# A change to a kernel

A Trainium2 kernel in Tile for eight cores. Each change is traced through the code before it is run; then its result is given, and at the end why.

## The inputs

From the reference program:

~~~python
kernel_name = 'mk_xattn_ffn_d1_seqx_r8_5b2e82'
~~~

The reference program's inputs, by name, type and shape, before any split over the cores:

~~~text
x: bfloat16 [16, 128, 128]
ctx_1024: bfloat16 [16, 128, 128]
L0_xattn_Wq: bfloat16 [128, 128]
L0_xattn_bq: bfloat16 [128]
L0_xattn_Wk: bfloat16 [128, 128]
L0_xattn_bk: bfloat16 [128]
L0_xattn_Wv: bfloat16 [128, 128]
L0_xattn_bv: bfloat16 [128]
L0_xattn_Wo: bfloat16 [128, 128]
L0_xattn_bo: bfloat16 [128]
L0_ffn_w1: bfloat16 [4, 128, 512]
L0_ffn_b1: bfloat16 [4, 512]
L0_ffn_w2: bfloat16 [4, 512, 128]
L0_ffn_b2: bfloat16 [4, 128]
L0_ffn_wr: bfloat16 [128, 4]
L0_ffn_br: bfloat16 [4]
~~~

## The kernel

This version passes the check below.

~~~python
import numpy as np
import concourse.bass as bass
import concourse.tile as tile
from concourse import mybir
BF = mybir.dt.bfloat16
F32 = mybir.dt.float32
ALU = mybir.AluOpType
ACT = mybir.ActivationFunctionType
AX = mybir.AxisListType
ET = mybir.EngineType
R8 = float(1.0 / np.sqrt(8.0))
EPS = 1e-5
CSH = 0.25
def input_shard_spec():
    sh = (("core_a", "core_b", "hbm"), None, None)
    return {"x": sh, "ctx_1024": sh}
def _bc(ap, axis, n):
    a = ap.unsqueeze(axis)
    shape = list(a.shape)
    shape[axis] = n
    return a.broadcast_to(shape)
def kernel(tc, ins, outs):
    nc = tc.nc
    out = outs[0]
    g = lambda n: ins[n]
    with (
        tc.sbuf_pool(name="sb", bufs=1) as sb,
        tc.psum_pool(name="ps", bufs=2) as ps,
    ):
        with tc.manual_schedule(engines={ET.Activation, ET.DVE, ET.PE, ET.SP, ET.Pool}):
            o_sb = body(tc, nc, g, sb, ps)
        every = [sb.tile([128, 8, 128], BF, name=f"every{b}") for b in range(2)]
        with tc.collective(replica_groups=[list(range(8))], shared_outs=[e[:] for e in every], sems=2) as cc:
            incs = [cc.remote_dma_broadcast_einops(every[b][:], o_sb[b][:], remote_sem=cc.sems[b], repeat="R p f -> S p R f") for b in range(2)]
            for b in range(2):
                cc.wait_inc(cc.sems[b], incs[b], acquire=[every[b][:]])
        for b in range(2):
            nc.sync.dma_start(out=out[:, :, :].rearrange("(r b) s d -> b s r d", b=2)[b], in_=every[b][:])
def body(tc, nc, g, sb, ps):
    V, S, PE, GP = nc.vector, nc.scalar, nc.tensor, nc.gpsimd
    def T(shape, name, dt=BF):
        return sb.tile(shape, dt, name=name)
    def P(tag, name, dt=F32):
        return ps.tile([128, 512 if dt == F32 else 1024], dt, name=name, tag=tag)
    def mm(o, l, r, start=False, stop=True):
        PE.matmul(o, l, r, start=start, stop=stop, skip_group_check=True)
    x_sb, c_sb = T([128, 2, 128], "x_sb"), T([128, 2, 128], "c_sb")
    wq, wk, wv, wo = (T([128, 128], n) for n in ("wq", "wk", "wv", "wo"))
    w1, w2 = T([128, 4, 512], "w1"), T([128, 16, 128], "w2")
    wr = T([128, 4], "wr")
    bqk = T([128, 2], "bqk")
    b1p, b2p, rowp = T([128, 512], "b1p"), T([128, 128], "b2p"), T([128, 264], "rowp")
    bvp, bop, brp = rowp[:, 0:128], rowp[:, 128:256], rowp[:, 256:260]
    D = nc.sync.dma_start
    D(out=wq[:], in_=g("L0_xattn_Wq")[:, :])
    S.dma_start(out=c_sb[:], in_=g("ctx_1024")[:, :, :].rearrange("b s d -> s b d"))
    D(out=x_sb[:], in_=g("x")[:, :, :].rearrange("b s d -> s b d"))
    S.dma_start(out=wk[:], in_=g("L0_xattn_Wk")[:, :])
    D(out=bqk[:, 1:2], in_=g("L0_xattn_bk")[:].unsqueeze(1))
    D(out=bqk[:, 0:1], in_=g("L0_xattn_bq")[:].unsqueeze(1))
    S.preload_act_table_set("natural_log_exp_and_others")
    sh = T([128, 160], "sh")
    ident = sh[:, 15:143]
    blk = T([128, 16], "blk")
    msk = T([128, 16, 32], "msk")
    kte, kto = T([128, 2, 144], "kte"), T([128, 2, 144], "kto")
    row0 = T([128, 128], "row0")
    ee = T([128, 4, 128], "ee")
    gbp = T([128, 16, 128], "gbp")
    nmk = T([128, 4, 4, 4], "nmk")
    one, on4, cen = T([128, 128], "one"), T([128, 128], "on4"), T([128, 128], "cen")
    lg = T([128, 2, 8], "lg", F32)
    mhalf, eps, ve = T([128, 1], "mhalf", F32), T([128, 1], "eps", F32), T([128, 2], "ve", F32)
    V.memset(sh[:], 0.0)
    V.memset(blk[:], 1.0)
    V.memset(msk[:], 0.0)
    V.memset(ee[:], 0.0)
    V.memset(eps[:], EPS)
    V.memset(kte[:], 0.0)
    V.memset(kto[:], 0.0)
    V.memset(rowp[:], 0.0)
    V.memset(row0[:], 0.0)
    V.memset(row0[0:1, :], 1.0)
    GP.affine_select(out=sh[:], in_=sh[:], pattern=[[-1, 160]], compare_op=ALU.not_equal, fill=1.0, base=15, channel_multiplier=1)
    GP.affine_select(out=blk[:], in_=blk[:], pattern=[[-8, 16]], compare_op=ALU.is_ge, fill=0.0, base=0, channel_multiplier=1)
    GP.affine_select(out=blk[:], in_=blk[:], pattern=[[8, 16]], compare_op=ALU.is_ge, fill=0.0, base=7, channel_multiplier=-1)
    GP.affine_select(out=msk[:], in_=msk[:], pattern=[[-1, 16], [0, 32]], compare_op=ALU.is_ge, fill=-1.0e30, base=0, channel_multiplier=1)
    blkq = T([128, 16], "blkq")
    GP.tensor_scalar(out=blkq[:], in0=blk[:], scalar1=bqk[:, 0:1], scalar2=R8, op0=ALU.mult, op1=ALU.mult)
    GP.memset(b1p[:], 0.0)
    GP.affine_select(out=ee[:], in_=ee[:], pattern=[[-1, 4], [0, 128]], compare_op=ALU.not_equal, fill=1.0 / (128 * CSH), base=0, channel_multiplier=1)
    GP.tensor_scalar(out=cen[:], in0=ident, scalar1=-1.0 / 128, scalar2=None, op0=ALU.add)
    GP.memset(mhalf[:], -0.5)
    GP.memset(on4[:], -CSH)
    GP.memset(one[:], 1.0)
    GP.memset(lg[:], -1.0e30)
    GP.memset(b2p[:], 0.0)
    GP.memset(nmk[:], 1.0)
    GP.affine_select(out=nmk[:], in_=nmk[:], pattern=[[1, 4], [0, 4], [-1, 4]], compare_op=ALU.not_equal, fill=0.0, base=0, channel_multiplier=0)
    GP.memset(gbp[:], 0.0)
    D(out=w1[:], in_=g("L0_ffn_w1")[:, :, :].rearrange("e d h -> d e h"))
    D(out=wv[:], in_=g("L0_xattn_Wv")[:, :])
    D(out=bvp[0:1, :], in_=g("L0_xattn_bv")[:].unsqueeze(0))
    D(out=b1p[0:4, :], in_=g("L0_ffn_b1")[:, :])
    D(out=wo[:], in_=g("L0_xattn_Wo")[:, :])
    D(out=bop[0:1, :], in_=g("L0_xattn_bo")[:].unsqueeze(0))
    D(out=w2[:], in_=g("L0_ffn_w2")[:, :, :].rearrange("e (j h) d -> h (e j) d", j=4))
    D(out=wr[:], in_=g("L0_ffn_wr")[:, :])
    D(out=brp[0:1, :], in_=g("L0_ffn_br")[:].unsqueeze(0))
    D(out=b2p[0:4, :], in_=g("L0_ffn_b2")[:, :])
    ws = T([128, 1], "ws", F32)
    wqc = T([128, 128], "wqc")
    V.tensor_reduce(out=ws[:], in_=wq[:], axis=AX.X, op=ALU.add)
    V.scalar_tensor_tensor(out=wqc[:], in0=ws[:].broadcast_to([128, 128]), scalar=-1.0 / 128, in1=wq[:], op0=ALU.mult, op1=ALU.add)
    cT, xT = T([128, 2, 128], "cT"), T([128, 2, 128], "xT")
    wkT, wvT, wqT, woT = (T([128, 128], n) for n in ("wkT", "wvT", "wqT", "woT"))
    st1 = T([128, 2, 6], "st1", F32)
    mv1 = T([128, 2, 2], "mv1", F32)
    ln1 = T([128, 2], "ln1", F32)
    std1, rst1 = T([128, 2], "std1", F32), T([128, 2], "rst1", F32)
    wq_p = P("tr", "wq_p", BF)
    PE.transpose(wq_p[:, 0:128], wqc[:], ident)
    S.copy(wqT[:], wq_p[:, 0:128])
    cT_p = P("tr", "cT_p", BF)
    for b in range(2):
        PE.transpose(cT_p[:, b * 128:(b + 1) * 128], c_sb[:, b, :], ident)
    V.tensor_copy(cT[:].rearrange("p b s -> p (b s)"), cT_p[:, 0:256])
    xT_p = P("o", "xT_p", BF)
    for b in range(2):
        PE.transpose(xT_p[:, b * 128:(b + 1) * 128], x_sb[:, b, :], ident)
    V.tensor_copy(xT[:].rearrange("p b s -> p (b s)"), xT_p[:, 0:256])
    wk_p = P("h", "wk_p", BF)
    PE.transpose(wk_p[:, 0:128], wk[:], ident)
    S.copy(wkT[:], wk_p[:, 0:128])
    q_p, k_p = [P("s", "q_p0"), P("o", "q_p1")], [P("h", "k_p0"), P("s", "k_p1")]
    qT = T([128, 2, 128], "qT")
    mm(q_p[0][:, 0:128], wqT[:], xT[:, 0, :], start=True)
    mm(k_p[0][:, 0:128], wkT[:], cT[:, 0, :], start=True)
    mm(q_p[1][:, 0:128], wqT[:], xT[:, 1, :], start=True)
    mm(k_p[1][:, 0:128], wkT[:], cT[:, 1, :], start=True)
    for b in range(2):
        V.bn_stats(out=st1[:, b, :], in_=x_sb[:, b, :])
    for b in range(2):
        V.bn_aggr(out=mv1[:, b, :], in_=st1[:, b, :])
    V.tensor_scalar(out=qT[:, 0, :], in0=q_p[0][:, 0:128], scalar1=R8, scalar2=None, op0=ALU.mult)
    V.tensor_scalar(out=kte[:, 0, 15:143], in0=k_p[0][:, 0:128], scalar1=bqk[:, 1:2], scalar2=None, op0=ALU.add)
    S.activation(kto[:, 0, 14:142], k_p[0][:, 0:128], ACT.Identity, bias=bqk[:, 1:2])
    S.activation(kte[:, 1, 15:143], k_p[1][:, 0:128], ACT.Identity, bias=bqk[:, 1:2])
    S.mul(qT[:, 1, :], q_p[1][:, 0:128], R8)
    S.activation(kto[:, 1, 14:142], k_p[1][:, 0:128], ACT.Identity, bias=bqk[:, 1:2])
    S.activation(ln1[:], mv1[:, :, 1], ACT.Ln, bias=eps[:])
    S.activation(std1[:], ln1[:], ACT.Exp, scale=0.5)
    S.activation(rst1[:], ln1[:], ACT.Exp, scale=-0.5)
    pr = [T([128, 16, 128], f"pr{b}") for b in range(2)]
    sc = [None, None]
    def qk_mul(b, r, u0, n):
        base = (kte, kto)[r][:, b, 2 * u0:2 * u0 + 128]
        src = bass.AP(tensor=base.tensor, offset=base.offset, ap=[base.ap[0], [2, n], [1, 128]])
        o = pr[b][:].rearrange("p (u r) s -> p r u s", r=2)[:, r, u0:u0 + n, :]
        V.tensor_tensor(out=o, in0=_bc(qT[:, b, :], 1, n), in1=src, op=ALU.mult)
    def qk_mm(b, r, u0, n):
        if sc[b] is None:
            sc[b] = P("s", f"sc{b}")
        for u in range(u0, u0 + n):
            w = 2 * u + r
            mm(sc[b][:, w * 16:w * 16 + 16], pr[b][:, w, :], blk[:], start=(w == 0), stop=False)
    dg = T([128, 2, 128], "dg")
    kb = T([128, 32], "kb")
    kbw = T([128, 2, 256], "kbw")
    v = T([128, 2, 128], "v")
    w1c = T([128, 4, 512], "w1c")
    def w1_mm(e):
        t = P("h", f"w1_p{e}")
        mm(t[:], cen[:], w1[:, e, :], start=True, stop=False)
        mm(t[:], ee[:, e, :], b1p[:])
        return t
    def w1_ev(e, t):
        S.copy(w1c[:, e, :], t[:])
    qk_mul(0, 0, 0, 8)
    qk_mul(0, 1, 0, 4)
    qk_mul(0, 1, 4, 4)
    V.tensor_scalar(out=dg[:, 0, :], in0=ident, scalar1=std1[:, 0:1], scalar2=None, op0=ALU.mult)
    qk_mul(1, 0, 0, 8)
    kb_p = P("tr", "kb_p")
    for b in range(2):
        mm(kb_p[:, b * 16:(b + 1) * 16], kte[:, b, 15:143], blkq[:], start=True)
    S.copy(kb[:], kb_p[:, 0:32])
    kbw_p = P("h", "kbw_p")
    mm(kbw_p[:], ident, msk[:].rearrange("p w c -> p (w c)"), start=True, stop=False)
    qk_mm(0, 0, 0, 8)
    for w in range(16):
        mm(kbw_p[:, w * 32:(w + 1) * 32], sh[:, w:w + 128], kb[:], stop=(w == 15))
    S.copy(kbw[:].rearrange("p b (w h) -> p w b h", h=16), kbw_p[:].rearrange("p (w b h) -> p w b h", b=2, h=16))
    qk_mm(0, 1, 0, 4)
    wv_p = P("tr", "wv_p", BF)
    PE.transpose(wv_p[:, 0:128], wv[:], ident)
    S.copy(wvT[:].rearrange("p (d h) -> p h d", d=8), wv_p[:, 0:128].rearrange("p (h d) -> p h d", d=8))
    t0 = w1_mm(0)
    qk_mm(0, 1, 4, 4)
    mm(sc[0][:, 0:256], dg[:, 0, :], kbw[:, 0, :], stop=False)
    v_p = P("tr", "v_p")
    for b in range(2):
        mm(v_p[:, b * 128:(b + 1) * 128], row0[:], bvp.rearrange("o (h d) -> o d h", d=8), start=True, stop=False)
        mm(v_p[:, b * 128:(b + 1) * 128], cT[:, b, :], wvT[:])
    S.copy(v[:].rearrange("p b c -> p (b c)"), v_p[:, 0:256])
    t1 = w1_mm(1)
    qk_mm(1, 0, 0, 8)
    nm = T([128, 2, 16], "nm")
    a = [T([128, 16, 16], f"a{b}") for b in range(2)]
    ash = [T([128, 16, 16], f"ash{b}") for b in range(2)]
    def maxes(b):
        V.tensor_reduce(out=nm[:, b, :], in_=sc[b][:, 0:256].rearrange("p (w h) -> p h w", w=16), axis=AX.X, op=ALU.max, negate=True)
        mm(sc[b][:, 0:256], ident, _bc(nm[:, b, :], 1, 16))
        S.activation(a[b][:].rearrange("p w h -> p (w h)"), sc[b][:, 0:256], ACT.Exp, scale=rst1[:, b:b + 1])
    def shifts(b):
        for h in range(2):
            ap_ = P("tr", f"ash_p{b}{h}")
            for w in range(8 * h, 8 * h + 8):
                c = (w - 8 * h) * 16
                mm(ap_[:, c:c + 16], sh[:, 30 - w:158 - w], a[b][:, w, :], start=(c == 0), stop=(c == 112))
            S.copy(ash[b][:, 8 * h:8 * h + 8, :].rearrange("p w h -> p (w h)"), ap_[:, 0:128])
    sm_p = [None, None]
    def sums(b):
        sm_p[b] = P("tr", f"sm{b}")
        for w in range(16):
            mm(sm_p[b][:, 0:16], ident, a[b][:, w, :], start=(w == 0), stop=(w == 15))
    maxes(0)
    w1_ev(0, t0)
    qk_mul(1, 1, 0, 4)
    qk_mm(1, 1, 0, 4)
    qk_mul(1, 1, 4, 4)
    V.tensor_scalar(out=dg[:, 1, :], in0=ident, scalar1=std1[:, 1:2], scalar2=None, op0=ALU.mult)
    qk_mm(1, 1, 4, 4)
    mm(sc[1][:, 0:256], dg[:, 1, :], kbw[:, 1, :], stop=False)
    shifts(0)
    maxes(1)
    w1_ev(1, t1)
    pv = [T([128, 16, 128], f"pv{b}") for b in range(2)]
    o_p = [None, None]
    def av(b, w0, n):
        if o_p[b] is None:
            o_p[b] = P("o", f"o_p{b}")
        V.tensor_tensor(
            out=pv[b][:, w0:w0 + n, :].rearrange("p w (d h) -> p w d h", h=16),
            in0=_bc(v[:, b, :].rearrange("p (d h) -> p d h", h=16), 1, n),
            in1=_bc(ash[b][:, w0:w0 + n, :], 2, 8), op=ALU.mult)
    def av_mm(b, w0, n):
        for w in range(w0, w0 + n):
            mm(o_p[b][:, 0:128], sh[:, w:w + 128], pv[b][:, w, :], start=(w == 0), stop=(w == 15))
    rc = T([128, 2, 16], "rc", F32)
    on = T([128, 2, 128], "on")
    oT = T([128, 2, 128], "oT")
    x2_p = [None, None]
    st2, mv2, rst2 = T([128, 2, 6], "st2", F32), T([128, 2, 2], "mv2", F32), T([128, 2], "rst2", F32)
    x2 = T([128, 2, 128], "x2", F32)
    xn2, xT2 = T([128, 2, 128], "xn2"), T([128, 2, 128], "xT2")
    def norm(b):
        V.reciprocal(rc[:, b, :], sm_p[b][:, 0:16])
        V.tensor_tensor(
            out=on[:, b, :].rearrange("p (h d) -> p d h", h=16),
            in0=o_p[b][:, 0:128].rearrange("p (d h) -> p d h", h=16),
            in1=_bc(rc[:, b, :], 1, 8), op=ALU.mult)
    def o_tr(b):
        t = P("tr", f"oT_p{b}", BF)
        PE.transpose(t[:, 0:128], on[:, b, :], ident)
        V.tensor_copy(oT[:, b, :], t[:, 0:128])
    def x2_seed(b):
        x2_p[b] = P("s", f"x2_p{b}")
        mm(x2_p[b][:, 0:128], ident, x_sb[:, b, :], start=True, stop=False)
        mm(x2_p[b][:, 0:128], row0[:], bop, stop=False)
    def ln2_stats(b):
        V.bn_stats(out=st2[:, b, :], in_=x2_p[b][:, 0:128])
        V.bn_aggr(out=mv2[:, b, :], in_=st2[:, b, :])
        V.tensor_scalar(out=ve[:, b:b + 1], in0=mv2[:, b, 1:2], scalar1=EPS, scalar2=None, op0=ALU.add)
        GP.tensor_tensor(out=rst2[:, b:b + 1], in0=ve[:, b:b + 1], in1=mhalf[:], op=ALU.pow)
    def ln2_norm(b):
        V.tensor_scalar(out=xn2[:, b, :], in0=x2_p[b][:, 0:128], scalar1=mv2[:, b, 0:1], scalar2=rst2[:, b:b + 1], op0=ALU.subtract, op1=ALU.mult)
    def ln2_tr(b):
        t = P("tr", f"xT2_p{b}", BF)
        PE.transpose(t[:, 0:128], xn2[:, b, :], ident)
        V.tensor_scalar(out=xT2[:, b, :], in0=t[:, 0:128], scalar1=CSH, scalar2=None, op0=ALU.add)
    gb = T([128, 4, 4], "gb")
    b1T = T([128, 4, 4], "b1T")
    rrow = T([128, 128], "rrow")
    top, hs = T([128, 2, 8], "top", F32), T([128, 2], "hs", F32)
    th, gt = T([128, 2, 4], "th", F32), T([128, 2, 4], "gt", F32)
    def router_mm(b):
        l_p = P("tr", f"l_p{b}")
        mm(l_p[:, 0:4], row0[:], brp, start=True, stop=False)
        mm(l_p[:, 0:4], on4[:], wr[:], stop=False)
        mm(l_p[:, 0:4], xT2[:, b, :], wr[:])
        return l_p
    def router(b, l_p):
        V.tensor_copy(lg[:, b, 0:4], l_p[:, 0:4])
        V.max(out=top[:, b, :], in_=lg[:, b, :])
        V.tensor_scalar(out=hs[:, b:b + 1], in0=top[:, b, 0:1], scalar1=top[:, b, 1:2], scalar2=-0.5, op0=ALU.add, op1=ALU.mult)
    def gates(b):
        S.activation(th[:, b, :], lg[:, b, 0:4], ACT.Tanh, bias=hs[:, b:b + 1])
        V.tensor_scalar(out=th[:, b, :], in0=th[:, b, :], scalar1=1.0, scalar2=0.5, op0=ALU.add, op1=ALU.mult)
        V.scalar_tensor_tensor(out=gt[:, b, :], in0=lg[:, b, 0:4], scalar=top[:, b, 1:2], in1=th[:, b, :], op0=ALU.is_ge, op1=ALU.mult)
    y_p = [None, None]
    hT = [[T([128, 512], f"hT{b}{e}") for e in range(4)] for b in range(2)]
    acc = T([128, 2, 128], "acc", F32)
    o_sb = [T([128, 128], f"o_sb{b}") for b in range(2)]
    def hw1(b, e):
        h_p = P("h", f"h{b}{e}")
        for j in range(4):
            mm(h_p[:, j * 128:(j + 1) * 128], w1c[:, e, j * 128:(j + 1) * 128], xT2[:, b, :], start=(j == 0), stop=(j == 3))
        S.activation(hT[b][e][:], h_p[:], ACT.Gelu)
    def yw2(b, e):
        if y_p[b] is None:
            y_p[b] = P("o", f"y_p{b}")
        for j in range(4):
            mm(y_p[b][:, e * 128:(e + 1) * 128], hT[b][e][:, j * 128:(j + 1) * 128], w2[:, e * 4 + j, :], start=(e == 0 and j == 0), stop=False)
        mm(y_p[b][:, e * 128:(e + 1) * 128], ee[:, e, :], rrow[:], stop=True)
    def combine(b, e):
        V.scalar_tensor_tensor(
            out=o_sb[b][:] if e == 3 else acc[:, b, :], in0=y_p[b][:, e * 128:(e + 1) * 128], scalar=gt[:, b, e:e + 1],
            in1=x2[:, b, :] if e == 0 else acc[:, b, :], op0=ALU.mult, op1=ALU.add)
    av(0, 0, 8)
    av(0, 8, 8)
    wo_p = P("h", "wo_p", BF)
    PE.transpose(wo_p[:, 0:128], wo[:], ident)
    sums(0)
    x2_seed(0)
    shifts(1)
    S.preload_act_table(ACT.Gelu)
    S.copy(woT[:], wo_p[:, 0:128])
    av_mm(0, 0, 8)
    av_mm(0, 8, 8)
    av(1, 0, 8)
    sums(1)
    x2_seed(1)
    t2 = w1_mm(2)
    w1_ev(2, t2)
    norm(0)
    av_mm(1, 0, 8)
    o_tr(0)
    av(1, 8, 4)
    mm(x2_p[0][:, 0:128], oT[:, 0, :], woT[:])
    av_mm(1, 8, 4)
    av(1, 12, 4)
    ln2_stats(0)
    av_mm(1, 12, 4)
    S.copy(x2[:, 0, :], x2_p[0][:, 0:128])
    t3 = w1_mm(3)
    w1_ev(3, t3)
    ln2_norm(0)
    norm(1)
    ln2_tr(0)
    o_tr(1)
    hw1(0, 0)
    mm(x2_p[1][:, 0:128], oT[:, 1, :], woT[:])
    S.copy(x2[:, 1, :], x2_p[1][:, 0:128])
    ln2_stats(1)
    hw1(0, 1)
    l0 = router_mm(0)
    b1T_p = P("tr", "b1T_p", BF)
    for j in range(4):
        PE.transpose(b1T_p[:, j * 128:(j + 1) * 128], b1p[:, j * 128:(j + 1) * 128], ident)
    S.activation(gb[:], b1T_p[:, 0:512].rearrange("p (j e) -> p e j", j=4)[:, 0:4, :], ACT.Gelu)
    router(0, l0)
    ln2_norm(1)
    V.tensor_tensor(out=gbp[:, :, 0:4], in0=_bc(gb[:].rearrange("p e j -> p (e j)"), 2, 4), in1=nmk[:].rearrange("p e j f -> p (e j) f"), op=ALU.mult)
    hw1(0, 2)
    ln2_tr(1)
    gates(0)
    c_p = P("tr", "c_p")
    mm(c_p[:, 0:128], one[:], b2p[:], start=True, stop=False)
    for k in range(16):
        mm(c_p[:, 0:128], gbp[:, k, :], w2[:, k, :], stop=(k == 15))
    V.tensor_scalar(out=rrow[:], in0=c_p[:, 0:128], scalar1=128 * CSH, scalar2=None, op0=ALU.mult)
    yw2(0, 0)
    hw1(0, 3)
    yw2(0, 1)
    l1 = router_mm(1)
    combine(0, 0)
    router(1, l1)
    combine(0, 1)
    hw1(1, 0)
    yw2(0, 2)
    combine(0, 2)
    gates(1)
    hw1(1, 1)
    yw2(0, 3)
    combine(0, 3)
    hw1(1, 2)
    yw2(1, 0)
    hw1(1, 3)
    yw2(1, 1)
    combine(1, 0)
    yw2(1, 2)
    combine(1, 1)
    yw2(1, 3)
    combine(1, 2)
    combine(1, 3)
    return o_sb
~~~

## The check

Each version is built for the chip and then run in the instruction-level simulator with its race detector on. The run must end, and the outputs must be finite and agree with the reference within bounds. A version can fail by a data race, a semaphore race, a deadlock, NaN or inf, wrong values, a read of memory that it has not written, or a refusal by the build. The simulator fills memory that was never written with NaN and refuses most reads of bytes that still belong to an earlier tile. Tile gives a tile its slot at its first write; tiles of one tag take their slots in the order in which the code first writes them, while other ready work may be reordered; a deadlock over slots is found when the kernel is built.

## Change 1, to the kernel above

~~~diff
--- before.py
+++ after.py
@@ -62,7 +62,7 @@
     sh = T([128, 160], "sh")
     ident = sh[:, 15:143]
     blk = T([128, 16], "blk")
-    msk = T([128, 16, 32], "msk")
+    msk = T([128, 16, 16], "msk")
     kte, kto = T([128, 2, 144], "kte"), T([128, 2, 144], "kto")
     row0 = T([128, 128], "row0")
     ee = T([128, 4, 128], "ee")
@@ -71,6 +71,8 @@
     one, on4, cen = T([128, 128], "one"), T([128, 128], "on4"), T([128, 128], "cen")
     lg = T([128, 2, 8], "lg", F32)
     mhalf, eps, ve = T([128, 1], "mhalf", F32), T([128, 1], "eps", F32), T([128, 2], "ve", F32)
+    zz = T([128, 128], "zz")
+    V.memset(zz[:], 0.0)
     V.memset(sh[:], 0.0)
     V.memset(blk[:], 1.0)
     V.memset(msk[:], 0.0)
@@ -81,23 +83,21 @@
     V.memset(rowp[:], 0.0)
     V.memset(row0[:], 0.0)
     V.memset(row0[0:1, :], 1.0)
+    V.memset(b1p[:], 0.0)
     GP.affine_select(out=sh[:], in_=sh[:], pattern=[[-1, 160]], compare_op=ALU.not_equal, fill=1.0, base=15, channel_multiplier=1)
     GP.affine_select(out=blk[:], in_=blk[:], pattern=[[-8, 16]], compare_op=ALU.is_ge, fill=0.0, base=0, channel_multiplier=1)
     GP.affine_select(out=blk[:], in_=blk[:], pattern=[[8, 16]], compare_op=ALU.is_ge, fill=0.0, base=7, channel_multiplier=-1)
-    GP.affine_select(out=msk[:], in_=msk[:], pattern=[[-1, 16], [0, 32]], compare_op=ALU.is_ge, fill=-1.0e30, base=0, channel_multiplier=1)
+    GP.affine_select(out=msk[:], in_=msk[:], pattern=[[-1, 16], [0, 16]], compare_op=ALU.is_ge, fill=-1.0e30, base=0, channel_multiplier=1)
+    GP.affine_select(out=ee[:], in_=ee[:], pattern=[[-1, 4], [0, 128]], compare_op=ALU.not_equal, fill=1.0 / (128 * CSH), base=0, channel_multiplier=1)
+    GP.tensor_scalar(out=cen[:], in0=ident, scalar1=-1.0 / 128, scalar2=None, op0=ALU.add)
     blkq = T([128, 16], "blkq")
     GP.tensor_scalar(out=blkq[:], in0=blk[:], scalar1=bqk[:, 0:1], scalar2=R8, op0=ALU.mult, op1=ALU.mult)
-    GP.memset(b1p[:], 0.0)
-    GP.affine_select(out=ee[:], in_=ee[:], pattern=[[-1, 4], [0, 128]], compare_op=ALU.not_equal, fill=1.0 / (128 * CSH), base=0, channel_multiplier=1)
-    GP.tensor_scalar(out=cen[:], in0=ident, scalar1=-1.0 / 128, scalar2=None, op0=ALU.add)
     GP.memset(mhalf[:], -0.5)
     GP.memset(on4[:], -CSH)
     GP.memset(one[:], 1.0)
     GP.memset(lg[:], -1.0e30)
     GP.memset(b2p[:], 0.0)
     GP.memset(nmk[:], 1.0)
-    GP.affine_select(out=nmk[:], in_=nmk[:], pattern=[[1, 4], [0, 4], [-1, 4]], compare_op=ALU.not_equal, fill=0.0, base=0, channel_multiplier=0)
-    GP.memset(gbp[:], 0.0)
     D(out=w1[:], in_=g("L0_ffn_w1")[:, :, :].rearrange("e d h -> d e h"))
     D(out=wv[:], in_=g("L0_xattn_Wv")[:, :])
     D(out=bvp[0:1, :], in_=g("L0_xattn_bv")[:].unsqueeze(0))
@@ -118,6 +118,11 @@
     mv1 = T([128, 2, 2], "mv1", F32)
     ln1 = T([128, 2], "ln1", F32)
     std1, rst1 = T([128, 2], "std1", F32), T([128, 2], "rst1", F32)
+    dmy = P("o", "dmy")
+    def warm(n, t):
+        for _ in range(n):
+            mm(t[:, 384:512], zz[:], zz[:], start=True)
+    warm(24, dmy)
     wq_p = P("tr", "wq_p", BF)
     PE.transpose(wq_p[:, 0:128], wqc[:], ident)
     S.copy(wqT[:], wq_p[:, 0:128])
@@ -129,28 +134,23 @@
     for b in range(2):
         PE.transpose(xT_p[:, b * 128:(b + 1) * 128], x_sb[:, b, :], ident)
     V.tensor_copy(xT[:].rearrange("p b s -> p (b s)"), xT_p[:, 0:256])
-    wk_p = P("h", "wk_p", BF)
+    wk_p = P("o", "wk_p", BF)
     PE.transpose(wk_p[:, 0:128], wk[:], ident)
     S.copy(wkT[:], wk_p[:, 0:128])
-    q_p, k_p = [P("s", "q_p0"), P("o", "q_p1")], [P("h", "k_p0"), P("s", "k_p1")]
+    q_p, k_p = [P("s", "q_p0"), P("s", "q_p1")], [P("h", "k_p0e"), P("h", "k_p0o"), P("o", "k_p1")]
     qT = T([128, 2, 128], "qT")
+    warm(4, q_p[0])
     mm(q_p[0][:, 0:128], wqT[:], xT[:, 0, :], start=True)
-    mm(k_p[0][:, 0:128], wkT[:], cT[:, 0, :], start=True)
+    for i in range(2):
+        mm(k_p[i][:, 0:128], wkT[:], cT[:, 0, :], start=True)
+    mm(k_p[2][:, 0:128], wkT[:], cT[:, 1, :], start=True)
     mm(q_p[1][:, 0:128], wqT[:], xT[:, 1, :], start=True)
-    mm(k_p[1][:, 0:128], wkT[:], cT[:, 1, :], start=True)
     for b in range(2):
         V.bn_stats(out=st1[:, b, :], in_=x_sb[:, b, :])
-    for b in range(2):
-        V.bn_aggr(out=mv1[:, b, :], in_=st1[:, b, :])
-    V.tensor_scalar(out=qT[:, 0, :], in0=q_p[0][:, 0:128], scalar1=R8, scalar2=None, op0=ALU.mult)
     V.tensor_scalar(out=kte[:, 0, 15:143], in0=k_p[0][:, 0:128], scalar1=bqk[:, 1:2], scalar2=None, op0=ALU.add)
-    S.activation(kto[:, 0, 14:142], k_p[0][:, 0:128], ACT.Identity, bias=bqk[:, 1:2])
-    S.activation(kte[:, 1, 15:143], k_p[1][:, 0:128], ACT.Identity, bias=bqk[:, 1:2])
-    S.mul(qT[:, 1, :], q_p[1][:, 0:128], R8)
-    S.activation(kto[:, 1, 14:142], k_p[1][:, 0:128], ACT.Identity, bias=bqk[:, 1:2])
-    S.activation(ln1[:], mv1[:, :, 1], ACT.Ln, bias=eps[:])
-    S.activation(std1[:], ln1[:], ACT.Exp, scale=0.5)
-    S.activation(rst1[:], ln1[:], ACT.Exp, scale=-0.5)
+    S.mul(qT[:, 0, :], q_p[0][:, 0:128], R8)
+    S.activation(kto[:, 0, 14:142], k_p[1][:, 0:128], ACT.Identity, bias=bqk[:, 1:2])
+    S.activation(kte[:, 1, 15:143], k_p[2][:, 0:128], ACT.Identity, bias=bqk[:, 1:2])
     pr = [T([128, 16, 128], f"pr{b}") for b in range(2)]
     sc = [None, None]
     def qk_mul(b, r, u0, n):
@@ -178,24 +178,45 @@
         S.copy(w1c[:, e, :], t[:])
     qk_mul(0, 0, 0, 8)
     qk_mul(0, 1, 0, 4)
+    for b in range(2):
+        V.bn_aggr(out=mv1[:, b, :], in_=st1[:, b, :])
     qk_mul(0, 1, 4, 4)
-    V.tensor_scalar(out=dg[:, 0, :], in0=ident, scalar1=std1[:, 0:1], scalar2=None, op0=ALU.mult)
     qk_mul(1, 0, 0, 8)
-    kb_p = P("tr", "kb_p")
-    for b in range(2):
-        mm(kb_p[:, b * 16:(b + 1) * 16], kte[:, b, 15:143], blkq[:], start=True)
-    S.copy(kb[:], kb_p[:, 0:32])
-    kbw_p = P("h", "kbw_p")
-    mm(kbw_p[:], ident, msk[:].rearrange("p w c -> p (w c)"), start=True, stop=False)
+    kb_p, kbw_p = [None, None], [None, None]
+    def kb_mm(b):
+        kb_p[b] = P("tr", f"kb_p{b}")
+        mm(kb_p[b][:, 0:16], kte[:, b, 15:143], blkq[:], start=True)
+        S.copy(kb[:, b * 16:(b + 1) * 16], kb_p[b][:, 0:16])
+    def kbw_seed(b):
+        kbw_p[b] = P("h", f"kbw_p{b}")
+        mm(kbw_p[b][:, 0:256], ident, msk[:].rearrange("p w c -> p (w c)"), start=True, stop=False)
+    def kbw_mm(b):
+        for w in range(16):
+            mm(kbw_p[b][:, w * 16:(w + 1) * 16], sh[:, w:w + 128], kb[:, b * 16:(b + 1) * 16], stop=(w == 15))
+    def kbw_ev(b):
+        S.copy(kbw[:, b, :], kbw_p[b][:, 0:256])
+    kb_mm(0)
+    kbw_seed(0)
+    kbw_seed(1)
+    kbw_mm(0)
+    S.mul(qT[:, 1, :], q_p[1][:, 0:128], R8)
+    S.activation(kto[:, 1, 14:142], k_p[2][:, 0:128], ACT.Identity, bias=bqk[:, 1:2])
+    kbw_ev(0)
+    S.activation(ln1[:], mv1[:, :, 1], ACT.Ln, bias=eps[:])
+    S.activation(std1[:], ln1[:], ACT.Exp, scale=0.5)
+    S.activation(rst1[:], ln1[:], ACT.Exp, scale=-0.5)
+    for b in range(2):
+        GP.tensor_scalar(out=dg[:, b, :], in0=ident, scalar1=std1[:, b:b + 1], scalar2=None, op0=ALU.mult)
+    GP.affine_select(out=nmk[:], in_=nmk[:], pattern=[[1, 4], [0, 4], [-1, 4]], compare_op=ALU.not_equal, fill=0.0, base=0, channel_multiplier=0)
+    GP.memset(gbp[:], 0.0)
     qk_mm(0, 0, 0, 8)
-    for w in range(16):
-        mm(kbw_p[:, w * 32:(w + 1) * 32], sh[:, w:w + 128], kb[:], stop=(w == 15))
-    S.copy(kbw[:].rearrange("p b (w h) -> p w b h", h=16), kbw_p[:].rearrange("p (w b h) -> p w b h", b=2, h=16))
+    kb_mm(1)
     qk_mm(0, 1, 0, 4)
+    kbw_mm(1)
     wv_p = P("tr", "wv_p", BF)
     PE.transpose(wv_p[:, 0:128], wv[:], ident)
     S.copy(wvT[:].rearrange("p (d h) -> p h d", d=8), wv_p[:, 0:128].rearrange("p (h d) -> p h d", d=8))
-    t0 = w1_mm(0)
+    kbw_ev(1)
     qk_mm(0, 1, 4, 4)
     mm(sc[0][:, 0:256], dg[:, 0, :], kbw[:, 0, :], stop=False)
     v_p = P("tr", "v_p")
@@ -203,7 +224,8 @@
         mm(v_p[:, b * 128:(b + 1) * 128], row0[:], bvp.rearrange("o (h d) -> o d h", d=8), start=True, stop=False)
         mm(v_p[:, b * 128:(b + 1) * 128], cT[:, b, :], wvT[:])
     S.copy(v[:].rearrange("p b c -> p (b c)"), v_p[:, 0:256])
-    t1 = w1_mm(1)
+    t0 = w1_mm(0)
+    w1_ev(0, t0)
     qk_mm(1, 0, 0, 8)
     nm = T([128, 2, 16], "nm")
     a = [T([128, 16, 16], f"a{b}") for b in range(2)]
@@ -219,22 +241,18 @@
                 c = (w - 8 * h) * 16
                 mm(ap_[:, c:c + 16], sh[:, 30 - w:158 - w], a[b][:, w, :], start=(c == 0), stop=(c == 112))
             S.copy(ash[b][:, 8 * h:8 * h + 8, :].rearrange("p w h -> p (w h)"), ap_[:, 0:128])
-    sm_p = [None, None]
-    def sums(b):
-        sm_p[b] = P("tr", f"sm{b}")
-        for w in range(16):
-            mm(sm_p[b][:, 0:16], ident, a[b][:, w, :], start=(w == 0), stop=(w == 15))
     maxes(0)
-    w1_ev(0, t0)
+    t1 = w1_mm(1)
+    w1_ev(1, t1)
     qk_mul(1, 1, 0, 4)
     qk_mm(1, 1, 0, 4)
     qk_mul(1, 1, 4, 4)
-    V.tensor_scalar(out=dg[:, 1, :], in0=ident, scalar1=std1[:, 1:2], scalar2=None, op0=ALU.mult)
     qk_mm(1, 1, 4, 4)
     mm(sc[1][:, 0:256], dg[:, 1, :], kbw[:, 1, :], stop=False)
     shifts(0)
     maxes(1)
-    w1_ev(1, t1)
+    t2 = w1_mm(2)
+    w1_ev(2, t2)
     pv = [T([128, 16, 128], f"pv{b}") for b in range(2)]
     o_p = [None, None]
     def av(b, w0, n):
@@ -246,7 +264,10 @@
             in1=_bc(ash[b][:, w0:w0 + n, :], 2, 8), op=ALU.mult)
     def av_mm(b, w0, n):
         for w in range(w0, w0 + n):
-            mm(o_p[b][:, 0:128], sh[:, w:w + 128], pv[b][:, w, :], start=(w == 0), stop=(w == 15))
+            mm(o_p[b][:, 0:128], sh[:, w:w + 128], pv[b][:, w, :], start=(w == 0), stop=False)
+    def sums(b):
+        for w in range(16):
+            mm(o_p[b][:, 128:144], ident, a[b][:, w, :], stop=(w == 15))
     rc = T([128, 2, 16], "rc", F32)
     on = T([128, 2, 128], "on")
     oT = T([128, 2, 128], "oT")
@@ -255,7 +276,7 @@
     x2 = T([128, 2, 128], "x2", F32)
     xn2, xT2 = T([128, 2, 128], "xn2"), T([128, 2, 128], "xT2")
     def norm(b):
-        V.reciprocal(rc[:, b, :], sm_p[b][:, 0:16])
+        V.reciprocal(rc[:, b, :], o_p[b][:, 128:144])
         V.tensor_tensor(
             out=on[:, b, :].rearrange("p (h d) -> p d h", h=16),
             in0=o_p[b][:, 0:128].rearrange("p (d h) -> p d h", h=16),
@@ -298,7 +319,7 @@
         S.activation(th[:, b, :], lg[:, b, 0:4], ACT.Tanh, bias=hs[:, b:b + 1])
         V.tensor_scalar(out=th[:, b, :], in0=th[:, b, :], scalar1=1.0, scalar2=0.5, op0=ALU.add, op1=ALU.mult)
         V.scalar_tensor_tensor(out=gt[:, b, :], in0=lg[:, b, 0:4], scalar=top[:, b, 1:2], in1=th[:, b, :], op0=ALU.is_ge, op1=ALU.mult)
-    y_p = [None, None]
+    y_p, yv = [[], []], {}
     hT = [[T([128, 512], f"hT{b}{e}") for e in range(4)] for b in range(2)]
     acc = T([128, 2, 128], "acc", F32)
     o_sb = [T([128, 128], f"o_sb{b}") for b in range(2)]
@@ -307,91 +328,94 @@
         for j in range(4):
             mm(h_p[:, j * 128:(j + 1) * 128], w1c[:, e, j * 128:(j + 1) * 128], xT2[:, b, :], start=(j == 0), stop=(j == 3))
         S.activation(hT[b][e][:], h_p[:], ACT.Gelu)
-    def yw2(b, e):
-        if y_p[b] is None:
-            y_p[b] = P("o", f"y_p{b}")
+    def yw2(b, e, tag=None):
+        if tag:
+            y_p[b] += [(P(tag, f"y_p{b}{e}"), e)]
+        t, e0 = y_p[b][-1]
+        yv[b, e] = t[:, (e - e0) * 128:(e - e0 + 1) * 128]
         for j in range(4):
-            mm(y_p[b][:, e * 128:(e + 1) * 128], hT[b][e][:, j * 128:(j + 1) * 128], w2[:, e * 4 + j, :], start=(e == 0 and j == 0), stop=False)
-        mm(y_p[b][:, e * 128:(e + 1) * 128], ee[:, e, :], rrow[:], stop=True)
+            mm(yv[b, e], hT[b][e][:, j * 128:(j + 1) * 128], w2[:, e * 4 + j, :], start=(e == e0 and j == 0), stop=False)
+        mm(yv[b, e], ee[:, e, :], rrow[:], stop=True)
     def combine(b, e):
         V.scalar_tensor_tensor(
-            out=o_sb[b][:] if e == 3 else acc[:, b, :], in0=y_p[b][:, e * 128:(e + 1) * 128], scalar=gt[:, b, e:e + 1],
+            out=o_sb[b][:] if e == 3 else acc[:, b, :], in0=yv[b, e], scalar=gt[:, b, e:e + 1],
             in1=x2[:, b, :] if e == 0 else acc[:, b, :], op0=ALU.mult, op1=ALU.add)
     av(0, 0, 8)
     av(0, 8, 8)
-    wo_p = P("h", "wo_p", BF)
+    shifts(1)
+    t3 = w1_mm(3)
+    w1_ev(3, t3)
+    wo_p = P("tr", "wo_p", BF)
     PE.transpose(wo_p[:, 0:128], wo[:], ident)
+    S.copy(woT[:], wo_p[:, 0:128])
+    b1T_p = P("tr", "b1T_p", BF)
+    for j in range(4):
+        PE.transpose(b1T_p[:, j * 128:(j + 1) * 128], b1p[:, j * 128:(j + 1) * 128], ident)
+    S.copy(b1T[:], b1T_p[:, 0:512].rearrange("p (j e) -> p e j", j=4)[:, 0:4, :])
+    S.preload_act_table(ACT.Gelu)
+    S.activation(gb[:], b1T[:], ACT.Gelu)
+    av_mm(0, 0, 8)
+    av_mm(0, 8, 8)
     sums(0)
     x2_seed(0)
-    shifts(1)
-    S.preload_act_table(ACT.Gelu)
-    S.copy(woT[:], wo_p[:, 0:128])
-    av_mm(0, 0, 8)
-    av_mm(0, 8, 8)
     av(1, 0, 8)
-    sums(1)
-    x2_seed(1)
-    t2 = w1_mm(2)
-    w1_ev(2, t2)
     norm(0)
     av_mm(1, 0, 8)
+    x2_seed(1)
     o_tr(0)
     av(1, 8, 4)
     mm(x2_p[0][:, 0:128], oT[:, 0, :], woT[:])
     av_mm(1, 8, 4)
+    sums(1)
+    V.tensor_tensor(out=gbp[:, :, 0:4], in0=_bc(gb[:].rearrange("p e j -> p (e j)"), 2, 4), in1=nmk[:].rearrange("p e j f -> p (e j) f"), op=ALU.mult)
     av(1, 12, 4)
     ln2_stats(0)
     av_mm(1, 12, 4)
     S.copy(x2[:, 0, :], x2_p[0][:, 0:128])
-    t3 = w1_mm(3)
-    w1_ev(3, t3)
+    c_p = P("h", "c_p")
+    mm(c_p[:, 0:128], one[:], b2p[:], start=True, stop=False)
+    for k in range(8):
+        mm(c_p[:, 0:128], gbp[:, k, :], w2[:, k, :], stop=False)
+    norm(1)
     ln2_norm(0)
-    norm(1)
+    o_tr(1)
+    mm(x2_p[1][:, 0:128], oT[:, 1, :], woT[:])
     ln2_tr(0)
-    o_tr(1)
     hw1(0, 0)
-    mm(x2_p[1][:, 0:128], oT[:, 1, :], woT[:])
+    ln2_stats(1)
     S.copy(x2[:, 1, :], x2_p[1][:, 0:128])
-    ln2_stats(1)
+    for k in range(8, 16):
+        mm(c_p[:, 0:128], gbp[:, k, :], w2[:, k, :], stop=(k == 15))
+    V.tensor_scalar(out=rrow[:], in0=c_p[:, 0:128], scalar1=128 * CSH, scalar2=None, op0=ALU.mult)
     hw1(0, 1)
     l0 = router_mm(0)
-    b1T_p = P("tr", "b1T_p", BF)
-    for j in range(4):
-        PE.transpose(b1T_p[:, j * 128:(j + 1) * 128], b1p[:, j * 128:(j + 1) * 128], ident)
-    S.activation(gb[:], b1T_p[:, 0:512].rearrange("p (j e) -> p e j", j=4)[:, 0:4, :], ACT.Gelu)
+    yw2(0, 0, "o")
     router(0, l0)
     ln2_norm(1)
-    V.tensor_tensor(out=gbp[:, :, 0:4], in0=_bc(gb[:].rearrange("p e j -> p (e j)"), 2, 4), in1=nmk[:].rearrange("p e j f -> p (e j) f"), op=ALU.mult)
     hw1(0, 2)
     ln2_tr(1)
     gates(0)
-    c_p = P("tr", "c_p")
-    mm(c_p[:, 0:128], one[:], b2p[:], start=True, stop=False)
-    for k in range(16):
-        mm(c_p[:, 0:128], gbp[:, k, :], w2[:, k, :], stop=(k == 15))
-    V.tensor_scalar(out=rrow[:], in0=c_p[:, 0:128], scalar1=128 * CSH, scalar2=None, op0=ALU.mult)
-    yw2(0, 0)
+    yw2(0, 1)
     hw1(0, 3)
-    yw2(0, 1)
+    yw2(0, 2, "s")
     l1 = router_mm(1)
     combine(0, 0)
     router(1, l1)
     combine(0, 1)
     hw1(1, 0)
-    yw2(0, 2)
+    yw2(0, 3)
+    hw1(1, 1)
+    gates(1)
     combine(0, 2)
-    gates(1)
-    hw1(1, 1)
-    yw2(0, 3)
     combine(0, 3)
+    yw2(1, 0, "o")
     hw1(1, 2)
-    yw2(1, 0)
+    yw2(1, 1)
     hw1(1, 3)
-    yw2(1, 1)
+    yw2(1, 2, "s")
     combine(1, 0)
-    yw2(1, 2)
     combine(1, 1)
-    yw2(1, 3)
+    yw2(1, 3, "tr")
     combine(1, 2)
     combine(1, 3)
     return o_sb
~~~

### Trace

1. The hunks, in order.
- `msk` shrinks to [128,16,16]; a new bf16 tile `zz` gets a DVE memset.
- `b1p`'s memset moves from Pool to DVE. The `ee` and `cen` operations move ahead of `blkq`; the `nmk` select and `gbp` memset move later.
- `dmy` (tag "o") and `warm` add matmuls on zeros.
- `wk_p` moves from "h" to "o". `q_p` uses "s" twice; `k_p` becomes three tiles ("h","h","o"). The ACT and DVE evacuations are reordered.
- `bn_aggr` moves in among the `qk_mul` calls. `kb_p` and `kbw_p` split per batch. The writers of `qT[:,1]` and `kto[:,1]` move down, with `ln1`, `std1`, `rst1`. `dg` goes to Pool.
- The `w1_mm` and `w1_ev` calls are respaced. The old `sums` with its `sm_p` tiles goes; the sums land in columns 128:144 of `o_p`.
- `y_p` is split over tags "o", "s" and "tr", with views in `yv`.
- The tail is reordered; `c_p` moves from "tr" to "h" and is filled in two halves.

2. `msk` and `zz`. The select pattern `[[-1, 16], [0, 16]]` covers 256 elements, as the tile does. `kbw_seed` streams `"p w c -> p (w c)"` as 256 columns into `kbw_p[b][:, 0:256]`. The shapes agree. `V.memset(zz[:], 0.0)` precedes every `warm`, so both matmul operands have a writer.

3. Constants. Does a DMA into `b1p[0:4]` collide with the memset? `V.memset(b1p[:], 0.0)` precedes that DMA in the code, so a write-after-write edge orders them. `cen` reads `ident`, made by the first select on `sh`. `nmk` is memset before its select, and `gbp` is memset before the DVE write of `gbp[:, :, 0:4]`. Closed.

4. `warm(24, dmy)` writes columns 384:512 of an "o" bank, 24 times, all start=True; nobody reads them. `warm(4, q_p[0])` does the same in the first "s" bank. The following `mm(q_p[0][:, 0:128], ..., start=True)` clears the bank's bits and overwrites its own columns, so the extra columns do no harm. The "o" tag runs `dmy`, `xT_p`, `wk_p`, `k_p1`: `wk_p` waits for the dummy matmuls and `k_p1` waits for the DVE copy to `xT`. Both lie earlier.

5. Projection evacuations. Every evacuation into `qT` and the K copies is now listed in code order.
- `V.tensor_scalar(out=kte[:, 0, 15:143], in0=k_p[0]...)` on DVE.
- `S.mul(qT[:, 0, :], q_p[0][:, 0:128], R8)`, then `kto[:, 0]` from `k_p[1]` and `kte[:, 1]` from `k_p[2]`, on ACT.
- `S.mul(qT[:, 1, :], ...)` and `kto[:, 1]` only after `kbw_mm(0)`.

The calls that read them, in code order, are `qk_mul(0, 0, 0, 8)`, `qk_mul(0, 1, 0, 4)`, the two `bn_aggr`, `qk_mul(0, 1, 4, 4)`, `qk_mul(1, 0, 0, 8)`, then `kb_mm(0)`, `kbw_seed(0)`, `kbw_seed(1)`, `kbw_mm(0)`, and only then `S.mul(qT[:, 1, :], ...)`.

6. Does `qk_mul(1, 0, 0, 8)` have all its inputs? Its body is `V.tensor_tensor(out=o, in0=_bc(qT[:, b, :], 1, n), in1=src, op=ALU.mult)`. With b=1, r=0, u0=0, n=8, `src` starts at `kte[:, 1, 0:128]` with steps of 2 up to offset 14, so it ends at column 142 of 144. The memset and the ACT copy of `kte[:, 1, 15:143]` both stand earlier; that operand is good.

`in0` is `qT[:, 1, :]`, elements 128 to 255 of the row. The only earlier write to `qT` is to `qT[:, 0, :]`, elements 0 to 127. There is no memset of `qT`. The former line that filled the second half before the `qk_mul` calls is removed, and its replacement stands after the read.

7. Could the later write still be served first? `qk_mul` runs when called, so its DVE instruction is recorded before the ACT multiply. Tile derives dependencies from access history: the read finds no writer of these bytes, and the subsequent `S.mul` becomes a write-after-read that must wait for the read. The edge therefore points the wrong way for the data. On every schedule that keeps it, the product takes bytes nobody has written. The tile belongs to a bufs=1 SBUF pool under its own name, so no earlier batch supplies a value. This is neither an unordered pair, since the edge exists, nor a deadlock.

8. Downstream: `pr[1]` even windows hold products with the NaN fill, and `qk_mm(1, 0, 0, 8)` accumulates them into `sc[1]`. `maxes(1)` and the rest of batch 1 would be NaN. The read comes first.

9. Other moved reads. `kto[:, 1]` is first read by `qk_mul(1, 1, 0, 4)`, after `maxes(0)`, and its ACT writer is earlier. `mv1` is complete before `ln1`. `dg` on Pool reads `ident` and `std1`, both SBUF, so the rule that GPSIMD cannot reach PSUM is respected. `kb[:, 16:32]` is written in `kb_mm(1)` before `kbw_mm(1)`.

10. Slots. "h" runs `k_p0e`, `k_p0o`, `kbw_p0`, `kbw_p1`, then the `w1` tiles, `c_p`, `h00`, `h01`. `kbw_p0` needs the DVE read of `k_p0e`, and `w1_p0` needs `kbw_ev(0)`; both are earlier. `c_p` is released by the `rrow` evacuation, which stands before `hw1(0, 1)`. In "s", `sc1` waits for the late `S.mul` on `q_p[1]`, which waits on a DVE multiply that needs nothing from `sc1`. No cycle is seen.

11. Sums in the `o_p` bank. As the Trainium skill's PSUM page states, start's flag clears the written-bits of the whole bank on its quadrants, and a later flagless matmul overwrites where the bit is clear. `av_mm` at w=0 clears; the first of `sums` overwrites columns 128:144, and the other 15 add. `sums(1)` falls between `av_mm(1, 8, 4)` and `av_mm(1, 12, 4)`, after the clear and on disjoint columns, so neither sum is lost.

12. Split `y_p`. For batch 0, e=0,1 use "o" with e0=0 and e=2,3 use "s" with e0=2, columns 0:128 and 128:256. For batch 1, e=3 gets a fresh "tr" bank with e0=3. `start=(e == e0 and j == 0)` clears each bank once. `rrow` is evacuated before `yw2(0, 0, "o")`. Closed.

13. Weighing: the pool, accumulation and tail changes hold. The moved `S.mul(qT[:, 1, :], ...)` leaves `qk_mul(1, 0, 0, 8)` reading 128 unwritten elements per partition, on every schedule and early in the run. The NaN spread of step 8 is its consequence. The forecast is a failure by a read of never-written memory, with NaN on the way as the nearest other description.

Verdict before the run: it reads memory that it has not written, or goes out of bounds (chance of passing: 3 in 100).

### Result

The version read memory that it had not written, or went out of bounds.

~~~text
concourse.bass_interp.WorkerFailure: Worker process crashed during simulation: 1 (exit code 1), 2 (exit code 1), 3 (exit code 1), 4 (exit code 1), 5 (exit code 1), 6 (exit code 1), 7 (exit code 1), 8 (exit code 1)
Worker 1 raised RuntimeError: Attempt to read data for sbuf tensor qT_240 (id: 50) accessed memory that's uninitialized
(The other workers' errors are in this exception's `raised`, and on stderr.)
~~~

## Trying a fix

Steps 6 and 7 found this fault: the message's `qT_240` is `qT`, whose elements 128 to 255 `qk_mul(1, 0, 0, 8)` reads before `S.mul(qT[:, 1, :], ...)`. Moving the call below that multiply supplies the writer and keeps the change's order on ACT.

~~~diff
--- before.py
+++ after.py
@@ -182,5 +182,4 @@
         V.bn_aggr(out=mv1[:, b, :], in_=st1[:, b, :])
     qk_mul(0, 1, 4, 4)
-    qk_mul(1, 0, 0, 8)
     kb_p, kbw_p = [None, None], [None, None]
     def kb_mm(b):
@@ -201,4 +200,5 @@
     kbw_mm(0)
     S.mul(qT[:, 1, :], q_p[1][:, 0:128], R8)
+    qk_mul(1, 0, 0, 8)
     S.activation(kto[:, 1, 14:142], k_p[2][:, 0:128], ACT.Identity, bias=bqk[:, 1:2])
     kbw_ev(0)
~~~

The read now follows both writers, so it waits for them. No other DVE instruction lies between the old and new place, so every engine keeps its order. `q_p[1]` is freed by the multiply before `sc1` takes its slot, and nothing in between needs the product. The sums sharing the `o_p` bank and the split `y_p` tiles were hidden behind the crash; their clears and columns agree with the code, leaving a modest risk. Chance of passing: 90 in 100.

The patched version passed the check.

The run confirms that the moved call ends the read of unwritten bytes and that nothing behind the crash fails the check; the patched version was not run on a chip. The patch cures the fault with no order beyond the data's own. It gives up no part of the change: only the point at which `qk_mul(1, 0, 0, 8)` may start moves behind the late multiply it needs.

## Why change 1 failed

The check's text says that a read of memory that the version has not written fails it. Tile draws its edges from the order of the code, so an edge makes a reader wait only for a writer that stands before it. Before the change, `S.mul(qT[:, 1, :], q_p[1][:, 0:128], R8)` stood before all the `qk_mul` calls, and that place alone protected the read, since `qT` has no memset.

A chip would be harmed too (not run): batch 1's even-window scores would be built from whatever bytes SBUF held.

The trace in hindsight. The forecast of the trace was right, and for the right cause. Steps 6 and 7 decided it, and both hold. One list in step 5 is loose: among the calls that read `qT` and the K copies it counts the two `bn_aggr`, `kbw_seed` and `kbw_mm`, which read neither; its order is right, and nothing turned on it. The patched version keeps the dummy matmuls, the sums in `o_p`, the Pool `dg` and the split `y_p`, so the doubts closed in steps 4 and 9 to 12 are settled for the check. Step 8's spread of NaN was never reached, because the simulator stopped at the read.

To carry over. When evacuations or other writes are moved later, list for each slice of the destination tile every call that reads it, and check that the writer of that slice, not merely of the tile, still stands before the first such call.
